# A change to a kernel

A Trainium2 kernel in raw Bass. Each change is traced through the code before it is run; then its result is given, and at the end why.

## The inputs

The reference program's inputs, by name, type and shape:

~~~text
x: float32 [1250, 768]
src: int32 [20000]
dst: int32 [20000]
edge_type_34: int32 [20000]
L0_gnn_W1: float32 [768, 768]
L0_gnn_b1: float32 [768]
L0_gnn_W2: float32 [768, 768]
L0_gnn_b2: float32 [768]
L1_gnn_W_rel: float32 [34, 768, 768]
L1_gnn_W_root: float32 [768, 768]
L1_gnn_b_rgcn: float32 [768]
L1_gnn_W_gcn: float32 [768, 768]
L1_gnn_b_gcn: float32 [768]
L2_gnn_W1: float32 [768, 768]
L2_gnn_att_src1: float32 [768]
L2_gnn_att_dst1: float32 [768]
L2_gnn_b1: float32 [768]
L2_gnn_W2: float32 [768, 768]
L2_gnn_att_src2: float32 [768]
L2_gnn_att_dst2: float32 [768]
L2_gnn_b2: float32 [768]
L3_gnn_W: float32 [768, 768]
L3_gnn_b: float32 [768]
~~~

## The kernel

This version passes the check below. Parts that the changes do not touch are left out, as marked.

~~~python
from contextlib import ExitStack
import concourse.bass as bass
from concourse import mybir
P = 128
F32 = mybir.dt.float32
F32R = mybir.dt.float32r
I32 = mybir.dt.int32
U16 = mybir.dt.uint16
BF16 = mybir.dt.bfloat16
ALU = mybir.AluOpType
ACT = mybir.ActivationFunctionType
AX = mybir.AxisListType
ds = bass.ds
FAR = 1.0e30
# ... lines 15 to 17 left out
QUAD = 4
LAND = 2 * QUAD
PAIRS = LAND // 2
RING = 4
# ... lines 22 to 24 left out
        self.const = sem("pre_const")
        self.zeros = sem("pre_zeros")
        self.rows = sem("pre_rows")
# ... lines 28 to 32 left out
        self.eq_done = sem("pre_eq_done")
        self.recs = sem("pre_recs")
        self.rec_ready = sem("pre_rec_ready")
        self.rec_copy = sem("pre_rec_copy")
        self.chain = sem("pre_chain")
class AdjSems:
    def __init__(self, sem):
        self.self_hot = sem("adj_self_hot")
        self.hot = sem("adj_hot")
        self.mm = sem("adj_mm")
        self.evac = sem("adj_evac")
        self.turned = sem("adj_turned")
        self.copied = sem("adj_copied")
        self.inv = sem("adj_inv")
        self.root = sem("adj_root")
        self.deg_max = sem("adj_deg_max")
        self.deg_turned = sem("adj_deg_turned")
        self.low_ctl = sem("adj_low_ctl")
        self.dinv = sem("adj_dinv")
# ... lines 52 to 62 stand in the diff
        self.got = [sem(f"rel_got{k}") for k in range(RING)]
        self.ready = sem("rel_ready")
        self.wgot = [sem(f"rel_wgot{k}") for k in range(RING)]
        self.copied = sem("rel_copied")
        self.whigh = sem("rel_whigh")
        self.h_back = sem("rel_h_back")
        self.turned = sem("rel_turned")
        self.high = sem("rel_high")
        self.low = sem("rel_low")
        self.mm = sem("rel_mm")
# ... lines 73 to 77 left out
        self.copied = sem("sum_copied")
        self.turned = sem("sum_turned")
        self.high = sem("sum_high")
        self.low = sem("sum_low")
        self.mm = sem("sum_mm")
# ... lines 83 to 86 left out
        self.ofree = sem("sum_ofree")
# ... lines 88 to 92 left out
        self.turned = sem(f"{name}_turned")
# ... lines 94 to 99 left out
        self.chain = sem(f"{name}_chain")
# ... lines 101 to 103 left out
        self.copied, self.turned, self.high, self.low, self.mm, self.ohigh, self.ofree = sems
        self.first, self.last = first, first + tiles
class Aggregation:
    def __init__(self, sem, name, sems, first, tiles, residual, normed, attention):
        self.high, self.low, self.mm, self.ofree = sems
        self.first, self.last = first, first + tiles
# ... lines 110 to 119 left out
def gnn_stack(nc, A, out):
    x, src, dst, rel = A["x"], A["src"], A["dst"], A["edge_type_34"]
    N, D = x.shape
    E = src.shape[0]
    NR = A["L1_gnn_W_rel"].shape[0]
    KB = D // P
    KG = KB // 2
    HF = D // 2
    NT = -(-N // P)
    NP = NT * P
    EC = -(-E // P)
    ECP = -(-(EC + QUAD - 1) // QUAD) * QUAD
    EFULL = E // P
    ELAST = E - EFULL * P
    CH = 2 * NR + (E - 1) // P
    CH = -(-CH // RING) * RING
    RC = CH + 1
    RIN = RC + RING + 1
# ... lines 138 to 140 left out
    x_state = nc.dram_tensor("x_state", (NP, D), F32).ap()
    h_table = nc.dram_tensor("h_table", (NP, D), F32).ap()
    records = nc.dram_tensor("records", (P * RC, 3), I32).ap()
# ... lines 144 to 146 left out
    with ExitStack() as ctx:
        def sb(name, shape, dt):
            return ctx.enter_context(nc.sbuf_tensor(name, shape, dt))
        def sem(name):
            return ctx.enter_context(nc.semaphore(name))
        adj = sb("adj", [P, NT, NP], U16)
        h_act = sb("h_act", [P, NT, D], F32)
        xw = sb("xw", [P, 2, NT, D + 2], F32R)
        w_a = sb("w_a", [P, 2, KB, D], F32R)
        land = sb("land", [P, KB + 4, D], F32)
        w_raw, rows = land[:, 0:KB, :], land[:, KB:KB + 4, :]
        y_ring = land[:, 0:LAND, :]
        agg_w = sb("agg_w", [P, 2, NT, P], F32R)[:]
        h_t = sb("h_t", [P, 2, KB, P], F32R)
        bias = rows[:, 3, :]
        iota_n = sb("iota_n", [P, NP], U16)
        ident = sb("ident", [P, P], F32)
        ones = sb("ones", [P, P], F32)
        ident_bf = sb("ident_bf", [P, P], BF16)
        consts = sb("consts", [P, 3], F32)
# ... lines 167 to 174 stand in the diff
        ctl_quad = sb("ctl_quad", [1, NT + 1], I32)
        ctl_col = sb("ctl_col", [1, NT], I32)
        ctl_low = sb("ctl_low", [1, 1], I32)
        deg = sb("deg", [P, NT], F32)
        dinv = sb("dinv", [P, NT], F32)
        att = sb("att", [P, 2, NT], F32)
        att_two = sb("att_two", [P, 2, 1], F32)
        seg_max = sb("seg_max", [P, 2, NT], F32)
# ... lines 183 to 187 left out
        small = bias[:, 0:8 * n_small].rearrange("p (a n) -> p a n", a=8)
# ... lines 189 to 191 left out
        w_slot = [w_a[:], w_b]
        x_ring = h_act[:, NT - RING:NT, :]
        y_part = xw[:, :, 0:LAND, 0:D]
        h_flat = h_act[:].rearrange("p t d -> p (t d)")
        rows_flat = rows.rearrange("p a d -> p (a d)")
        raw_flat = w_raw.rearrange("p k d -> p (k d)")
# ... lines 198 to 210 stand in the diff
        logit = [rows_flat[:, g * (NP // 2):(g + 1) * (NP // 2)].rearrange("p (s d) -> p s d", d=P) for g in range(2)]
        agg_flat = agg_f.rearrange("p a s d -> p (a s d)")
        low_best = raw_flat[:, 0:NP]
        att_junk = [raw_flat[:, 2 * NP + k * D:2 * NP + (k + 1) * D] for k in range(2)]
        pen = raw_flat[:, NP:NP + NP // 2].bitcast(BF16).rearrange("p (u n) -> p u n", u=2)
        xtile = rows[:, 2, :]
        att_rows = [xtile, bias]
# ... lines 218 to 225 stand in the diff
        stage_b = rows_flat[0:32, 3 * P:6 * P].bitcast(I32).rearrange("p (a n) -> p a n", a=3)
        float_a = rows_flat[:, 6 * P:9 * P].rearrange("p (a n) -> p a n", a=3)
        float_b = rows_flat[0:32, 9 * P:12 * P].rearrange("p (a n) -> p a n", a=3)
        col_up = rows_flat[:, 12 * P:12 * P + ECP]
        col_down = rows_flat[:, 12 * P + ECP:12 * P + 2 * ECP]
        work0 = 54 * P
        work_i = h_flat[:, work0:work0 + ECP].bitcast(I32)
        work_f = h_flat[:, work0 + ECP:work0 + 2 * ECP]
        col_no = h_flat[:, work0 + 2 * ECP:work0 + 3 * ECP]
        before = h_flat[:, work0 + 3 * ECP:work0 + 3 * ECP + P]
        ps = ctx.enter_context(nc.psum_tensor("ps", [P, 8, 512], F32))
        ps_flat = ps[:].rearrange("p b n -> p (b n)")
        turn_bank = (0, 1, 6)
        def turn_out(k):
# ... lines 240 to 245 stand in the diff
            return ap.rearrange("p (h n) -> p h n", h=2)
        LIST = ["L0a", "L0b"] + ["rel"] * NR + ["root", "L1", "L2a", "L2b", "L3"]
        w_no = {n: LIST.index(n) for n in ("L0a", "L0b", "rel", "root", "L1", "L2a", "L2b", "L3")}
        w_land = [sem(f"w_land{h}") for h in range(2)]
        bias_land = sem("bias_land")
        BIAS_ORDER = ("L0a", "L0b", "sum", "L1", "L2a", "L2b", "L3")
        w_high = sem("w_high")
        w_low = sem("w_low")
# ... lines 254 to 260 stand in the diff
        C = AdjSems(sem)
        LN = NormSems(sem)
        STAGES = ("L0a", "L0b", "L1", "L2a", "L2b", "L3")
        t_sems = [sem(f"t_{n}") for n in ("copied", "turned", "high", "low", "mm", "ohigh", "ofree")]
        g_sems = [sem(f"g_{n}") for n in ("high", "low", "mm", "ofree")]
        RESID = ("L0b", "L1", "L2b", "L3")
        T = {n: Transform(t_sems, i * NT, NT) for i, n in enumerate(STAGES)}
        G = {n: Aggregation(sem, "g" + n, g_sems, i * NT, NT, n in RESID, n != "L3", n in ("L2a", "L2b"))
             for i, n in enumerate(STAGES)}
        S = {n: ScoreSems(sem, "s" + n) for n in ("L2a", "L2b")}
        R = RelSems(sem)
# ... lines 272 to 275 left out
        BIAS = {"L0a": "L0_gnn_b1", "L0b": "L0_gnn_b2", "L1": "L1_gnn_b_gcn", "L2a": "L2_gnn_b1", "L2b": "L2_gnn_b2",
                "L3": "L3_gnn_b"}
        DENSE = {"L0a": "L0_gnn_W1", "L0b": "L0_gnn_W2", "root": "L1_gnn_W_root", "L1": "L1_gnn_W_gcn",
                 "L2a": "L2_gnn_W1", "L2b": "L2_gnn_W2", "L3": "L3_gnn_W"}
        BH = NT // 2
        def tile_pairs(eng, body):
            with eng.Fori(0, NT // 2 - 1) as i:
                for u in range(2):
                    body(2 * i + u, u, True, True)
            body(NT - 2, 0, True, False)
            body(NT - 1, 1, False, False)
# ... lines 287 to 289 left out
        def quads(eng, t):
            q0, q1 = bounds(eng, ctl_quad, t, QMAX)
            return q0, q1, eng.value_load(ctl_col[0:1, ds(t, 1)], min_val=0, max_val=EC - 1)
        def column(c0, q, q0, k, last=ECP - 1):
            return nc.s_assert_within(c0 + q * QUAD + k - q0 * QUAD, 0, last,
                                      skip_runtime_bounds_check_because="a tile's quads end within the padded columns")
# ... lines 296 to 299 left out
        def tile_rows(ap, t):
            return ap[:, ds(t, 1), :].rearrange("p a d -> p (a d)")
        def landed(q, k):
            return y_ring[:, ds(q % 2 * QUAD + k, 1), :].rearrange("p a d -> p (a d)")
        def part(a, q, k):
            return y_part[:, a, ds(q % 2 * QUAD + k, 1), :].rearrange("p a d -> p (a d)")
        def score_row(t, which):
# ... lines 307 to 312 stand in the diff
            for a, v in enumerate((src, dst, rel)):
                sp.dma_start(stage_b[0:EFULL - P, a, :], v[P * P:EFULL * P].rearrange("(j i) -> j i", i=P))\
# ... lines 315 to 320 stand in the diff
            sp.dma_start(message_rows[:, EC:ECP, :], zero_rows)\
              .then_inc(x_ready, 16)
# ... lines 323 to 331 stand in the diff
                    half_weights(h, w)
            def bias_row(name, after, count):
                sp.wait_ge(after, count)
                sp.dma_start(bias, A[name].rearrange("(a d) -> a d", a=1).broadcast_to([P, D])).then_inc(bias_land, 16)
            def residual_tiles(n):
                g = G[n]
                if n not in S:
                    sp.wait_ge(T[n].turned, KG * T[n].last)
                    sp.dma_start(x_place(n, 0), x_state[0:P, :]).then_inc(x_land[0], 16)
                def one(t, u, more, _):
# ... lines 342 to 351 left out
                    if n != "L3":
                        sp.dma_start(x_state[ds(t * P, P), :], xtile).then_inc(g.xout, 16)
# ... lines 354 to 356 left out
                        sp.dma_start(out[t * P:N, :], xtile[0:LASTROWS, :]).then_inc(g.xout, 16)
                    if n == "L0b":
                        sp.wait_ge(g.table, 16 * t)
                        sp.wait_ge(g.act, t + 1)
                        sp.dma_start(h_table[ds(t * P, P), :], tile_rows(h_act, t)).then_inc(g.table, 16)
                tile_pairs(sp, one)
# ... lines 363 to 384 stand in the diff
            dense_weights(w_no["rel"], w_rel[0])
            residual_tiles("L0b")
            with sp.Fori(1, NR) as r:
                for h in range(2):
                    sp.wait_ge(w_low, r * 2 + (w_no["rel"] * 2 - 1 + h))
                    sp.dma_start(w_raw[:, 3 * h:3 * h + 3, :],
                                 w_rel[ds(r, 1), 3 * h * P:3 * (h + 1) * P, :].rearrange("a (k p) d -> p (a k) d", p=P))\
                      .then_inc(w_land[h], 16)
            dense_weights(w_no["root"], A[DENSE["root"]])
            sp.wait_ge(w_low, 2 * (w_no["root"] + 1))
# ... lines 395 to 412 left out
            residual_tiles("L1")
# ... lines 414 to 428 left out
            residual_tiles("L3")
        @block.gpsimd
        def _(pool):
# ... lines 432 to 446 left out
            pool.iota(col_up, pattern=[[1, ECP]], base=1, channel_multiplier=0,
                      allow_small_or_imprecise_dtypes=True).then_inc(pre.const, 1)
            pool.iota(col_down, pattern=[[-1, ECP]], base=ECP, channel_multiplier=0,
                      allow_small_or_imprecise_dtypes=True).then_inc(pre.const, 1)
            pool.wait_ge(pre.const, 11)
            pool.affine_select(out=ident[:], in_=ident[:], compare_op=ALU.not_equal, fill=1.0, base=0,
                               pattern=[[-1, P]], channel_multiplier=1).then_inc(pre.const, 1)
            pool.affine_select(out=before[:], in_=before[:], compare_op=ALU.is_gt, fill=0.0, base=0,
                               pattern=[[1, P]], channel_multiplier=-1).then_inc(pre.const, 1)
            pool.memset(rec_init[:, :, 0:2], 0).then_inc(pre.const, 1)
            pool.iota(rec_init[:, :, 2:3], pattern=[[0, RIN // 2], [P, 2], [1, 1]], base=ECP * P, channel_multiplier=1).then_inc(pre.const, 1)
# ... lines 458 to 479 stand in the diff
            pool.memset(rec_in[:, RC:RIN, 0:2], 0).then_inc(R.addr, 1)
            pool.dma_start(rec_in[:, 0:RC, :], records.rearrange("(p c) w -> p c w", p=P)).then_inc(rec_back, 16)
            pool.wait_ge(rec_back, 16)
            def gather(c, k, copies):
                pool.tensor_copy(gather_at[:, k, :], rec_in[:, ds(c, 1), 0:2].rearrange("p a w -> p (a w)"))\
                    .then_inc(R.addr, 1)
                pool.wait_ge(R.addr, copies)
                pool.sem_inc(turn_taken, 1)
                pool.indirect_dma_start(out=x_ring[:, k, :], out_offset=None, in_=h_table,
                                        in_offset=bass.IndirectOffsetOnAxis(gather_at[:, k, 0:1], 0)).then_inc(R.got[k], 16)
            def gather_weight(k):
                pool.indirect_dma_start(out=w_at[:, k:k + 1], out_offset=None, in_=inv_table,
                                        in_offset=bass.IndirectOffsetOnAxis(gather_at[:, k, 1:2], 0)).then_inc(R.wgot[k], 16)
# ... lines 493 to 533 left out
        def _(act):
            def split_high(n, slot, after, count):
                act.wait_ge(after, count)
                for h in range(2):
                    act.wait_ge(w_land[h], n * 16 + 16)
                    act.activation(w_slot[slot][:, 0, 3 * h:3 * h + 3, :], w_raw[:, 3 * h:3 * h + 3, :], ACT.Copy)\
                       .then_inc(w_high, 1)
# ... lines 541 to 547 left out
            def transform(n):
                s = T[n]
                turn_high(s, s.first, False)
                def one(t, u, more, _):
                    if more:
                        turn_high(s, t + (s.first + 1), True)
                    act.wait_ge(s.mm, KG * t + KG * (s.first + 1))
                    act.activation(halves(tile_rows(xw[:, 0, :, 0:D], t)), acc_out(u), ACT.Copy,
                                   scale=dinv[:, ds(t, 1)] if n not in S else 1.0).then_inc(s.ohigh, 1)
                    if n in S:
                        act.wait_ge(S[n].kept, t + 1)
                        act.wait_ge(S[n].best, 2 * t)
                        for k in range(2):
                            act.activation(pen[:, k, :], adj[:, ds(t, 1), k * (NP // 2):(k + 1) * (NP // 2)]
                                           .rearrange("p a n -> p (a n)"), ACT.Relu,
                                           bias=consts[:, 1:2], scale=-FAR).then_inc(S[n].pen, 1)
                tile_pairs(act, one)
            def root_and_relu(s, t, root):
                if root:
                    act.wait_ge(s.stat, t + 1)
                    act.activation(mv[:, 2:3], mv[:, 1:2], ACT.Sqrt, bias=consts[:, 0:1]).then_inc(s.root, 1)
                act.wait_ge(s.norm, t + 1)
                act.activation(tile_rows(h_act, t), tile_rows(h_act, t), ACT.Relu).then_inc(s.act, 1)
# ... lines 571 to 585 left out
            def agg_gat(n, following):
                g, s = G[n], S[n]
                def weights(t, busy):
                    act.wait_ge(s.row, t + 1)
                    for k in range(2):
                        if busy:
                            act.wait_ge(g.low, 2 * t + (2 * g.first + k - 1))
                        for b in range(BH):
                            ins = act.activation(logit[k][:, b, :], score_row(t, 0), ACT.Identity,
                                                 bias=att_s[:, BH * k + b:BH * k + b + 1])
# ... lines 596 to 599 left out
                    for k in range(2):
                        act.wait_ge(s.mask, 2 * t + (k + 1))
                        if busy:
                            act.wait_ge(g.mm, 2 * t + (2 * g.first + k - 1))
                        act.activation(agg_w[:, 0, BH * k:BH * (k + 1), :], logit[k], ACT.Copy).then_inc(g.high, 1)
                act.wait_ge(s.turned, 1)
                weights(0, False)
                split_high(w_no[following], 0, T[n].mm, KG * T[n].last)
                def one(t, u, more, _):
                    if more:
# ... lines 610 to 630 stand in the diff
            split_high(w_no["rel"], 0, T["L0b"].mm, KG * T["L0b"].last)
            agg_gcn("L0b")
            act.sem_inc(R.yout, 2)
            act.wait_ge(G["L0b"].mm, 2 * G["L0b"].last)
            def rel_split(r, slot, first):
                for p in range(first, first + 2):
                    act.wait_ge(w_land[p // 3], r * 16 + (w_no["rel"] * 16 + 16))
                    act.activation(w_slot[slot][:, 0, p, :], w_raw[:, p, :], ACT.Copy).then_inc(R.whigh, 1)
# ... lines 639 to 649 left out
            with act.Fori(0, NR // 2) as i:
                for u in range(2):
                    r = 2 * i + u
                    c0, c1 = bounds(act, ctl_rel, r, CH)
# ... lines 654 to 691 left out
        def _(dve):
            done = [0]
            def link(ins):
                done[0] += 1
                ins.then_inc(pre.chain, 1)
                dve.wait_ge(pre.chain, done[0])
            def split_low(n, slot):
                at = n if n <= w_no["rel"] else n - NR
                for h in range(2):
                    dve.wait_ge(w_high, at * 2 + (h + 1))
                    w = w_slot[slot]
                    dve.tensor_tensor(w[:, 1, 3 * h:3 * h + 3, :], w_raw[:, 3 * h:3 * h + 3, :],
                                      w[:, 0, 3 * h:3 * h + 3, :].bitcast(F32), ALU.subtract).then_inc(w_low, 1)
# ... lines 705 to 709 left out
            def transform(n):
                s = T[n]
                def copy(t, u):
                    dve.tensor_copy(rows[:, u, :], tile_rows(h_act, t)).then_inc(s.copied, 1)
                copy(0, 0)
                copy(1, 1)
                turn_low(s, s.first)
                if n in S:
                    dve.memset(low_best, 4.0 * FAR).then_inc(S[n].kept, 1)
                    dve.wait_ge(S[n].att_row, 32)
                def one(t, u, more, two):
                    if more:
                        turn_low(s, t + (s.first + 1))
                    if two:
                        dve.wait_ge(s.turned, KG * t + KG * (s.first + 1))
                        copy(t + 2, u)
                    dve.wait_ge(s.ohigh, t + (s.first + 1))
                    ins = dve.scalar_tensor_tensor(
                        halves(tile_rows(xw[:, 1, :, 0:D], t)), acc_out(u), 1.0 if n in S else dinv[:, ds(t, 1)],
                        halves(tile_rows(xw[:, 0, :, 0:D], t).bitcast(F32)), ALU.mult, ALU.subtract)
                    if n in S:
                        dve.wait_ge(S[n].kept, t + 1)
                        dve.sem_inc(turn_taken, 1)
                        for k in range(2):
                            ins = dve.tensor_tensor_reduce(halves(att_junk[k]), acc_out(u), halves(att_rows[k]),
                                                           1.0, 0.0, ALU.mult, ALU.add, att_two[:, k, :])
                    ins.then_inc(s.ofree, 1)
                    if n in S:
                        dve.wait_ge(s.ofree, t + (s.first + 3))
                        dve.tensor_copy(att[:, :, ds(t, 1)], att_two[:]).then_inc(S[n].kept, 1)
                        dve.wait_ge(S[n].kept, t + 2)
                        dve.wait_ge(S[n].best, 2 * t)
                        for k in range(2):
                            at = slice(k * (NP // 2), (k + 1) * (NP // 2))
# ... lines 744 to 751 stand in the diff
                dve.bn_stats(stats[:, 1, :], xtile[:, HF:D]).then_inc(s.chain, 1)
                dve.wait_ge(s.chain, wait_chain + 1)
                dve.sem_inc(turn_taken, 1)
                dve.bn_aggr(mv[:, 0:2], stats[:].rearrange("p a b -> p (a b)")).then_inc(s.stat, 1)
                dve.wait_ge(s.root, t + 1)
                dve.reciprocal(mv[:, 3:4], mv[:, 2:3]).then_inc(s.chain, 1)
                dve.wait_ge(s.chain, wait_chain + 2)
                dve.wait_ge(s.stat, t + 1)
                dve.tensor_scalar(tile_rows(h_act, t), xtile, mv[:, 0:1], mv[:, 3:4], ALU.subtract, ALU.mult)\
                   .then_inc(s.norm, 1)
            def finish(n, t, u):
                g = G[n]
                dve.wait_ge(g.mm, 2 * t + 2 * (g.first + 1))
                scale = dinv[:, ds(t, 1)]
                if n in S:
                    dve.reciprocal(mv[:, 4:5], ps[:, 3 + 2 * u, HF:HF + 1]).then_inc(g.chain, 1)
                    dve.wait_ge(g.chain, (3 * t if n in RESID else t) + 1)
                    scale = mv[:, 4:5]
                ins = dve.scalar_tensor_tensor(halves(tile_rows(h_act, t)), acc_out(u), scale, halves(bias),
# ... lines 771 to 803 left out
            def agg_gat(n, following):
# ... lines 805 to 834 left out
                dve.wait_ge(bias_land, 16 * (BIAS_ORDER.index(n) + 1))
                def one(t, u, more, two):
                    if more:
                        weights(t + 1, two)
                    finish(n, t, u)
                tile_pairs(dve, one)
            dve.wait_ge(pre.const, 16)
            dve.tensor_copy(ident_bf[:], ident[:]).then_inc(pre.floats, 1)
            dve.wait_ge(pre.rows, 48)
# ... lines 844 to 849 stand in the diff
            link(dve.tensor_copy(work_i, edge[:, 1, :]))
            link(dve.tensor_scalar(work_i, work_i, 7, None, ALU.arith_shift_right))
            link(dve.tensor_copy(work_f, work_i))
            tile_of = work_f.unsqueeze(1).broadcast_to([P, NT, ECP])
            link(dve.tensor_tensor(eq_tile, tile_of, col_no[:, 0:NT].unsqueeze(2).broadcast_to([P, NT, ECP]), ALU.is_equal))
            for k, cols in enumerate((col_up, col_down)):
                link(dve.tensor_tensor(eq_work, eq_tile, cols.unsqueeze(1).broadcast_to([P, NT, ECP]), ALU.mult))
                ins = dve.tensor_reduce(small[:, 0, NT * k:NT * (k + 1)], eq_work, AX.X, ALU.max)
# ... lines 858 to 915 left out
            dve.tensor_copy(lane_f, lane_i)
            link(dve.tensor_copy(chunk_f, chunk_i))
            link(dve.scalar_tensor_tensor(lane_f, lane_f, float(RC), chunk_f, ALU.mult, ALU.add))
            link(dve.tensor_scalar(chunk_f, edge[:, 2, :], 0.0, consts[:, 2:3], ALU.is_lt, ALU.mult))
            dve.tensor_tensor(rec_out[:, :, 0], lane_f, chunk_f, ALU.add)
            dve.tensor_scalar(rec_out[:, :, 1], edge[:, 0, :], 0.0, None, ALU.max)
# ... lines 922 to 962 stand in the diff
            transform("L0b")
            split_low(w_no["rel"], 0)
            agg_gcn("L0b")
            def quad_columns():
                q_first, q_base, q_delta = att[0:1, 0, :], att[0:1, 1, :], seg_max[0:1, 0, :]
                dve.wait_ge(R.addr, 1)
# ... lines 969 to 990 left out
            def rel_split(r, slot, first):
                w = w_slot[slot]
                for p in range(first, first + 2):
                    dve.wait_ge(R.whigh, r * KB + (p + 1 - KB))
                    ins = dve.tensor_tensor(w[:, 1, p, :], w_raw[:, p, :], w[:, 0, p, :].bitcast(F32), ALU.subtract)
# ... lines 996 to 1062 left out
        def _(pe):
# ... lines 1064 to 1068 left out
            def products(s, t, g, w, acc, stop):
                pe.wait_ge(s.low, KG * t + (g + 1))
                for k in (2 * g, 2 * g + 1):
                    for a, b in ((0, 0), (0, 1), (1, 0)):
                        for h in range(2):
                            ins = pe.matmul(acc(h), h_t[:, a, k, :], w[:, b, k, h * HF:(h + 1) * HF],
                                            start=(k == 0 and a == 0 and b == 0),
                                            stop=(stop and k == KB - 1 and a == 1), skip_group_check=True)
                ins.then_inc(s.mm, 1)
            def transform(n):
                s = T[n]
                pe.wait_ge(w_low, 2 * (w_no[n] + 1))
                pe.wait_ge(s.copied, s.first + 1)
                turn(s, rows[:, 0, :])
                def one(t, u, more, _):
                    for g in range(KG):
                        if g == 0:
                            pe.wait_ge(s.ofree, t + (s.first + 1))
                        products(s, t + s.first, g, w_a, lambda h: ps[:, 2 + 2 * u + h, 0:HF], True)
                        if g == 0 and more:
                            pe.wait_ge(s.copied, t + (s.first + 2))
                            pe.wait_ge(s.low, KG * t + KG * (s.first + 1))
                            turn(s, rows[:, 1 - u, :])
                tile_pairs(pe, one)
            def aggregate(n):
# ... lines 1094 to 1110 left out
                def one(t, u, more, _):
                    if gat and more:
                        rows_of_scores(t + 1)
                    for k in range(2):
# ... lines 1115 to 1117 left out
                        def block_products(b, parts):
                            for a, c in parts:
                                first, last = b == 0 and a == 0 and c == 0, b == NT - 1 and (gat and a == 1 or not gat and c == 1)
                                for h in range(2):
                                    wide = HF + (2 if gat and h == 1 else 0)
                                    ins = pe.matmul(ps[:, 2 + 2 * u + h, 0:wide], agg_w[:, a, b, :],
                                                    xw[:, c, b, h * HF:h * HF + wide], start=first, stop=last,
                                                    skip_group_check=True)
                            return ins
                        blocks = range(BH * k, BH * (k + 1))
                        if gat:
                            for b in blocks:
                                ins = block_products(b, ((0, 0), (0, 1), (1, 0)))
                        else:
# ... lines 1132 to 1135 left out
                            for b in blocks[1:]:
                                ins = block_products(b, ((0, 0), (0, 1)))
# ... lines 1138 to 1141 left out
            for a in range(3):
                pe.transpose(ps[:, 0, a * P:(a + 1) * P], float_a[:, a, :], ident[:])
                ins = pe.transpose(ps[:, 1, a * 32:(a + 1) * 32], float_b[:, a, :], ident[0:32, 0:32])
            ins.then_inc(pre.pe_step, 1)
            pe.wait_ge(pre.dve_step, 1)
            pe.transpose(ps[0:2 * NT, 2, 0:P], small[:, 0, 0:2 * NT], ident[:]).then_inc(pre.pe_step, 1)
            pe.wait_ge(pre.dve_step, 2)
            pe.matmul(ps[0:1, 3, 0:2 * NT], small[0:2 * NT, 1, 0:1], ident[0:2 * NT, 0:2 * NT], start=True, stop=True)\
              .then_inc(pre.pe_step, 1)
            pe.wait_ge(pre.dve_step, 3)
            own = small[:, 3, 0:NR]
# ... lines 1153 to 1184 stand in the diff
            def rel_acc(c):
                return lambda h: ps[:, ds(c % 2 * 2 + (2 + h), 1), 0:HF]
            pe.wait_ge(R.copied, 1)
            turn(R, rows[:, 0, :])
            with pe.Fori(0, NR // 2) as i:
                for u in range(2):
                    r = 2 * i + u
                    pe.wait_ge(w_low, r * 2 + 2 * (w_no["rel"] + 1))
                    pe.sem_inc(turn_taken, 1)
                    c0, c1 = bounds(pe, ctl_rel, r, CH)
# ... lines 1195 to 1251 left out
~~~

## The check

Each version is built for the chip and then run in the instruction-level simulator with its race detector on. The run must end, and the outputs must be finite and agree with the reference within bounds. A version can fail by a data race, a semaphore race, a deadlock, NaN or inf, wrong values, a read of memory that it has not written, or a refusal by the build. The simulator fills memory that was never written with NaN and refuses most reads of bytes that still belong to an earlier tile. The race detector takes semaphore waits and drains, with what follows from them, as order. Queue order serves between TensorE's matmuls and transposes, except in the row-tile case below; on another engine it does not order a compute instruction's write after an earlier compute instruction's read, whatever the distance. It also counts as data races, when nothing orders them, two engines on one PSUM bank and 32-partition quadrant, reads included; two matmuls from different row tiles of one tiling mode into one bank and quadrant; and two Pool instructions in which different Q7 cores both read or both write the same 16 partitions, the cores being counted from each operand's start partition. A wait on an engine's compute instruction covers its earlier compute instructions. Most reads of SBUF or PSUM bytes last written under another tensor's name are refused, padding included.

## Change 1, to the kernel above

~~~diff
--- before.py
+++ after.py
@@ -52,11 +52,13 @@
         self.chain = sem("adj_chain")
 class NormSems:
     def __init__(self, sem):
-        self.stat = sem("ln0_stat")
+        self.chain = sem("ln0_chain")
+        self.read = sem("ln0_read")
         self.root = sem("ln0_root")
-        self.norm = sem("ln0_norm")
+        self.rstd = sem("ln0_rstd")
+        self.x = sem("ln0_x")
         self.act = sem("ln0_act")
-        self.chain = sem("ln0_chain")
+        self.raw = sem("ln0_raw")
 class RelSems:
     def __init__(self, sem):
         self.addr = sem("rel_addr")
@@ -167,8 +169,8 @@
         node_of = sb("node_of", [P, NT], F32)
         edge = sb("edge", [P, 3, ECP], F32)
         rec_out = sb("rec_out", [P, ECP, 4], I32)
-        rec_stage = sb("rec_stage", [P, 4, 4], I32)
-        gather_at, scatter_at = rec_stage[:, :, 0:2], rec_stage[:, :, 2:3]
+        rec_stage = sb("rec_stage", [P, 8, 4], I32)
+        gather_at, scatter_at = rec_stage[:, 0:RING, 0:2], rec_stage[:, 0:RING, 2:3]
         w_at = sb("w_at", [P, RING], F32)
         ctl_rel = sb("ctl_rel", [1, NR + 2], I32)
         ctl_half = sb("ctl_half", [1, 2], I32)
@@ -198,13 +200,17 @@
         n_eq = NR * ECP
         QMAX = NT * (ECP // QUAD)
         rec_in = rows_flat[:, D:D + 3 * RIN].bitcast(I32).rearrange("p (c w) -> p c w", w=3)
-        rec_init = raw_flat[:, n_eq // 2:n_eq // 2 + 3 * RIN].bitcast(I32).rearrange("p (c w) -> p c w", w=3)
+        adj_flat = adj[:].rearrange("p s d -> p (s d)")
+        rec_init = adj_flat[:, n_eq:n_eq + 6 * RIN].bitcast(I32).rearrange("p (c w) -> p c w", w=3)
+        x_at = -(-(n_eq + 6 * RIN) // 64) * 64
+        x_in = adj_flat[:, x_at:x_at + 4 * D].bitcast(F32).rearrange("p (u d) -> p u d", u=2)
+        x_mean, x_dev, x_rstd, x_shift = att[:, 0, :], att[:, 1, :], seg_max[:, 0, :], seg_max[:, 1, :]
         run_count = h_flat[:, 0:n_eq]
-        eq_rel = raw_flat[:, 0:n_eq // 2].bitcast(BF16)
+        eq_rel = adj_flat[:, 0:n_eq].bitcast(BF16)
         eq_tile = h_flat[:, 0:NT * ECP].rearrange("p (t j) -> p t j", t=NT)
         eq_work = h_flat[:, NT * ECP:2 * NT * ECP].rearrange("p (t j) -> p t j", t=NT)
         ohw = P + NP + NR
-        oh = h_flat[:, n_eq:n_eq + ohw].bitcast(BF16).rearrange("p (u n) -> p u n", u=2)
+        oh = raw_flat[:, 0:2 * ohw].bitcast(BF16).rearrange("p (u n) -> p u n", u=QUAD)
         quad_col = rec_out[0:1, :, :].rearrange("p c w -> p (c w)")[:, 0:QMAX]
         quad_acc, quad_step = rows[0:1, 2, 0:QMAX], rows[0:1, 3, 0:QMAX]
         adj_t = rows_flat[:, 0:NP]
@@ -218,8 +224,8 @@
         def x_place(n, u):
             return xtile if n in ("L2a", "L2b") else rows[:, u, :]
         def x_count(n, t, u):
-            return t * 8 + (16 - 8 * u + ("", "L0b", "L1", "L3").index(n) * 8 * NT)
-        self_hot = rows_flat[:, NP:NP + (NP + NR) // 2].bitcast(BF16)
+            return t * 8 + (16 - 8 * u + (1 + ("L0b", "L1", "L3").index(n)) * 8 * NT)
+        zeros = rows_flat[:, NP:NP + 256].bitcast(BF16)
         diag = rows_flat[:, NP:NP + 2 * P]
         zero_rows = agg_flat[:, 0:3 * D].rearrange("p (r d) -> p r d", d=D)
         stage_a = rows_flat[:, 0:3 * P].bitcast(I32).rearrange("p (a n) -> p a n", a=3)
@@ -240,6 +246,12 @@
             return ps[:, turn_bank[k // 2], (k % 2) * P:(k % 2 + 1) * P]
         def turn_group(g):
             return ps[:, turn_bank[g], 0:2 * P]
+        def first_turn(k):
+            return ps[:, 3 + k // 2, (k % 2) * P:(k % 2 + 1) * P]
+        def first_group(g):
+            return ps[:, 3 + g, 0:2 * P].rearrange("p (k n) -> p k n", k=2)
+        first_acc = ps[:, 6:8, 0:HF]
+        turn_blocks = ((3, 0, 4), (4, 4, 8), (5, 8, NT))
         def acc_out(u):
             return ps[:, 2 + 2 * u:4 + 2 * u, 0:HF]
         def halves(ap):
@@ -254,7 +266,7 @@
         pre = EdgeSems(sem)
         x_land = [sem(f"x_land{u}") for u in range(2)]
         x_ready = sem("x_ready")
-        rec_slot = [sem(f"rec_slot{k}") for k in range(4)]
+        rec_set = [sem(f"rec_set{u}") for u in range(2)]
         rec_back = sem("rec_back")
         inv_store = sem("inv_store")
         turn_taken = sem("turn_taken")
@@ -307,6 +319,9 @@
             return ps_flat[:, ds(t % 2 * (6 * 512) + which * 512, P)]
         @block.sync
         def _(sp):
+            def half_weights(h, w):
+                sp.dma_start(w_raw[:, 3 * h:3 * h + 3, :], w[3 * h * P:3 * (h + 1) * P, :].rearrange("(k p) d -> p k d", p=P))\
+                  .then_inc(w_land[h], 16)
             for a, v in enumerate((src, dst, rel)):
                 sp.dma_start(stage_a[:, a, :], v[0:P * P].rearrange("(j i) -> j i", i=P)).then_inc(pre.rows, 16)
             sp.wait_ge(pre.pads, 1)
@@ -315,6 +330,8 @@
                   .then_inc(pre.rows2, 16)
                 sp.dma_start(stage_b[EFULL - P:EFULL - P + 1, a, 0:ELAST], v[EFULL * P:E].rearrange("(j i) -> j i", j=1))\
                   .then_inc(pre.rows2, 16)
+            for h in range(2):
+                half_weights(h, A[DENSE["L0a"]])
             sp.dma_start(x_state[0:N, :], x).then_inc(x_ready, 16)
             sp.wait_ge(pre.zeros, 1)
             sp.dma_start(x_state[N:NP, :], zero_rows[0:NP - N, 0, :]).then_inc(x_ready, 16)
@@ -323,9 +340,6 @@
             sp.dma_start(message_rows[ELAST:P, EC - 1:EC, :], zero_rows[ELAST:P, 0:1, :]).then_inc(x_ready, 16)
             sp.wait_ge(pre.const, 16)
             sp.dma_start(records.rearrange("(p c) w -> p c w", p=P), rec_init[:, 0:RC, :]).then_inc(pre.recs, 16)
-            def half_weights(h, w):
-                sp.dma_start(w_raw[:, 3 * h:3 * h + 3, :], w[3 * h * P:3 * (h + 1) * P, :].rearrange("(k p) d -> p k d", p=P))\
-                  .then_inc(w_land[h], 16)
             def dense_weights(n, w):
                 for h in range(2):
                     sp.wait_ge(w_low, 2 * n - 1 + h)
@@ -363,22 +377,18 @@
                 sp.wait_ge(g.xout, 16 * NT)
                 if n == "L0b":
                     sp.wait_ge(g.table, 16 * NT)
-            sp.wait_ge(pre.eq_done, 1)
-            sp.wait_ge(pre.recs, 16)
-            for h in range(2):
-                half_weights(h, A[DENSE["L0a"]])
+            sp.wait_ge(x_ready, 16 * 4)
+            for t in range(NT):
+                if t >= 2:
+                    sp.wait_ge(LN.read, t - 1)
+                sp.dma_start(x_in[:, t % 2, :], x_state[t * P:(t + 1) * P, :]).then_inc(x_land[t % 2], 16)
+            sp.wait_ge(pre.rec_ready, 1)
+            sp.dma_start(h_act[:], x_state.rearrange("(t p) d -> p t d", p=P)).then_inc(LN.x, 16)
             sp.wait_ge(C.inv, NT)
             sp.dma_start(inv_table.rearrange("(t p r) a -> p t (r a)", p=P, r=NR), inv_cnt).then_inc(inv_store, 16)
-            sp.wait_ge(x_ready, 16 * 4)
-            sp.wait_ge(C.turned, NT)
-            for u in range(2):
-                sp.dma_start(rows[:, 1 + u, :], x_state[u * P:(u + 1) * P, :]).then_inc(x_land[u], 16)
-            with sp.Fori(1, NT // 2) as i:
-                for u in range(2):
-                    sp.wait_ge(LN.norm, 2 * i + (u - 1))
-                    sp.dma_start(rows[:, 1 + u, :], x_state[ds(i * (2 * P) + u * P, P), :]).then_inc(x_land[u], 16)
             sp.wait_ge(inv_store, 16)
             bias_row(BIAS["L0a"], C.dinv, 1)
+            sp.wait_ge(C.evac, NT)
             dense_weights(w_no["L0b"], A[DENSE["L0b"]])
             bias_row(BIAS["L0b"], G["L0a"].ofree, G["L0a"].last + 2)
             w_rel = A["L1_gnn_W_rel"]
@@ -458,22 +468,23 @@
             pool.iota(rec_out[:, :, 3:4], pattern=[[P, ECP], [1, 1]], base=0, channel_multiplier=1).then_inc(pre.const, 1)
             pool.wait_ge(pre.recs, 16)
             pool.wait_ge(pre.rec_ready, 1)
-            def put(j, k, turn):
-                pool.wait_ge(rec_slot[k], 16 * turn)
+            def put(j, u, n, turn):
+                pool.wait_ge(rec_set[u], 64 * turn)
                 pool.sem_inc(turn_taken, 1)
-                pool.tensor_copy(rec_stage[:, k, :], rec_out[:, ds(j, 1), :].rearrange("p a w -> p (a w)"))\
-                    .then_inc(pre.rec_copy, 1)
-                pool.wait_ge(pre.rec_copy, j + 1)
+                pool.tensor_copy(rec_stage[:, 4 * u:4 * u + n, :], rec_out[:, ds(j, n), :]).then_inc(pre.rec_copy, 1)
+                pool.wait_ge(pre.rec_copy, 2 * turn + (u + 1))
                 pool.sem_inc(turn_taken, 1)
-                pool.indirect_dma_start(out=records, out_offset=bass.IndirectOffsetOnAxis(rec_stage[:, k, 0:1], 0),
-                                        in_=rec_stage[:, k, 1:4], in_offset=None).then_inc(rec_slot[k], 16)
-            with pool.Fori(0, (EC - 1) // 4) as i:
-                for k in range(4):
-                    put(4 * i + k, k, i)
-            for j in range((EC - 1) // 4 * 4, EC):
-                put(j, j % 4, j // 4)
-            for k in range(4):
-                pool.wait_ge(rec_slot[k], 16 * len(range(k, EC, 4)))
+                for k in range(4 * u, 4 * u + n):
+                    pool.indirect_dma_start(out=records, out_offset=bass.IndirectOffsetOnAxis(rec_stage[:, k, 0:1], 0),
+                                            in_=rec_stage[:, k, 1:4], in_offset=None).then_inc(rec_set[u], 16)
+            eights, rest = EC // 8, EC % 8
+            with pool.Fori(0, eights) as i:
+                for u in range(2):
+                    put(8 * i + 4 * u, u, 4, i)
+            for u, n in enumerate((min(rest, 4), rest - min(rest, 4))):
+                if n:
+                    put(8 * eights + 4 * u, u, n, eights)
+                pool.wait_ge(rec_set[u], 64 * eights + 16 * n)
             pool.wait_ge(inv_store, 16)
             pool.wait_ge(G["L0b"].table, 16 * NT)
             pool.wait_ge(G["L0b"].xout, 16 * NT)
@@ -610,21 +621,61 @@
                         weights(t + 1, True)
                     root_and_relu(g, t, n in RESID)
                 tile_pairs(act, one)
+            split_high(w_no["L0a"], 0, pre.const, 16)
+            for t in range(NT):
+                xt = x_in[:, t % 2, :]
+                act.wait_ge(x_land[t % 2], 16 * (t // 2 + 1))
+                act.activation(xw[:, 0, 0, 0:D], xt, ACT.Copy, scale=-1.0 / D, accum_out=x_mean[:, t:t + 1]).then_inc(LN.chain, 1)
+                act.wait_ge(LN.chain, t + 1)
+                act.activation(xw[:, 0, 1, 0:D], xt, ACT.Square, bias=x_mean[:, t:t + 1], accum_out=x_dev[:, t:t + 1])\
+                   .then_inc(LN.read, 1)
+            act.wait_ge(LN.read, NT)
+            act.activation(x_rstd, x_dev, ACT.Sqrt, bias=consts[:, 0:1], scale=1.0 / D).then_inc(LN.root, 1)
+            F = T["L0a"]
+            def evacuate(t):
+                q1 = act.value_load(ctl_quad[0:1, ds(t + 1, 1)], min_val=0, max_val=QMAX)
+                act.wait_ge(C.mm, q1 * QUAD + QUAD)
+                act.wait_ge(C.turned, 3 * t)
+                act.activation(adj_t, ps_flat[:, 0:NP], ACT.Copy, accum_out=deg[:, ds(t, 1)]).then_inc(C.evac, 1)
+            def first_relu(t):
+                act.activation(tile_rows(h_act, t), tile_rows(h_act, t), ACT.Relu, bias=x_shift[:, ds(t, 1)],
+                               scale=x_rstd[:, ds(t, 1)]).then_inc(LN.act, 1)
+            def first_high(t, busy):
+                for g in range(KG):
+                    act.wait_ge(F.turned, KG * t + (g + 1))
+                    if busy:
+                        act.wait_ge(F.mm, KG * t + (g + 1 - KG))
+                    act.activation(h_t[:, 0, 2 * g:2 * g + 2, :], first_group(g), ACT.Copy).then_inc(F.high, 1)
+            def raw_out(t):
+                act.wait_ge(F.mm, KG * t + KG)
+                act.activation(halves(tile_rows(h_act, t)), first_acc, ACT.Copy).then_inc(LN.raw, 1)
+            def turned_out(t):
+                for k, (bank, b0, b1) in enumerate(turn_blocks):
+                    act.wait_ge(C.turned, 3 * t + (k + 1))
+                    act.activation(adj[:, b0:b1, ds(t * P, P)], ps[:, bank, 0:(b1 - b0) * P].rearrange("p (s d) -> p s d", d=P),
+                                   ACT.Copy).then_inc(C.copied, 1)
             act.wait_ge(pre.tile_ctl, 2)
-            act.wait_ge(pre.const, 16)
-            with act.Fori(0, NT) as t:
-                q1 = act.value_load(ctl_quad[0:1, ds(t + 1, 1)], min_val=0, max_val=QMAX)
-                act.wait_ge(C.mm, q1 * QUAD + 2)
-                act.wait_ge(C.turned, t)
-                act.activation(adj_t, ps_flat[:, 0:NP], ACT.Copy, accum_out=deg[:, ds(t, 1)]).then_inc(C.evac, 1)
-                act.wait_ge(C.turned, t + 1)
-                act.activation(adj[:, :, ds(t * P, P)], ps_flat[:, 3 * 512:3 * 512 + NP].rearrange("p (s d) -> p s d", d=P),
-                               ACT.Copy).then_inc(C.copied, 1)
+            evacuate(0)
+            act.wait_ge(LN.x, 16)
+            act.wait_ge(LN.rstd, 1)
+            first_relu(0)
+            first_high(0, False)
+            act.wait_ge(pre.recs, 16)
+            turned_out(0)
+            for t in range(1, NT):
+                first_relu(t)
+            with act.Fori(1, NT) as t:
+                evacuate(t)
+                first_high(t, True)
+                raw_out(t - 1)
+                turned_out(t)
+            raw_out(NT - 1)
             act.wait_ge(C.evac, NT)
             act.activation(small[:, 7, 0:NT], deg[:], ACT.Sqrt).then_inc(C.root, 1)
-            split_high(w_no["L0a"], 0, C.evac, NT)
-            tile_pairs(act, lambda t, u, more, _: root_and_relu(LN, t, True))
-            transform("L0a")
+            act.wait_ge(C.dinv, 1)
+            with act.Fori(0, NT) as t:
+                act.activation(tile_rows(xw[:, 0, :, 0:D], t), tile_rows(h_act, t), ACT.Copy, scale=dinv[:, ds(t, 1)])\
+                   .then_inc(F.ohigh, 1)
             split_high(w_no["L0b"], 0, T["L0a"].mm, KG * T["L0a"].last)
             agg_gcn("L0a")
             transform("L0b")
@@ -744,8 +795,6 @@
                             dve.wait_ge(S[n].pen, 2 * t + (k + 1))
                             dve.scalar_tensor_tensor(low_best[:, at], pen[:, k, :], att_s[:, ds(t, 1)], low_best[:, at],
                                                      ALU.subtract, ALU.min).then_inc(S[n].best, 1)
-                if n == STAGES[0]:
-                    dve.sem_inc(s.ofree, 2)
                 tile_pairs(dve, one)
             def normalize(s, t, xtile, wait_chain):
                 dve.bn_stats(stats[:, 0, :], xtile[:, 0:HF])
@@ -844,6 +893,7 @@
             dve.tensor_copy(float_a, stage_a).then_inc(pre.floats, 1)
             dve.wait_ge(pre.rows2, 96)
             dve.tensor_copy(float_b, stage_b).then_inc(pre.floats, 1)
+            split_low(w_no["L0a"], 0)
             dve.wait_ge(pre.pe_step, 1)
             dve.tensor_copy(edge[:, :, 0:P], ps[:, 0, 0:3 * P].rearrange("p (a n) -> p a n", a=3))
             link(dve.tensor_copy(edge[:, :, P:ECP], ps[:, 1, 0:96].rearrange("p (a n) -> p a n", a=3)))
@@ -922,41 +972,53 @@
             link(dve.scalar_tensor_tensor(work_f, edge[:, 1, :], float(NR), edge[:, 2, :], ALU.mult, ALU.add))
             dve.tensor_scalar(rec_out[:, :, 2], work_f, 0.0, None, ALU.max).then_inc(pre.rec_ready, 1)
             dve.wait_ge(pre.rec_ready, 1)
-            link(dve.memset(self_hot[:, NP:NP + NR], 0.0))
+            dve.memset(zeros, 0.0).then_inc(C.self_hot, 1)
+            dve.wait_ge(LN.root, 1)
+            link(dve.reciprocal(x_rstd, x_rstd))
+            dve.tensor_tensor(x_shift, x_mean, x_rstd, ALU.mult).then_inc(LN.rstd, 1)
+            F = T["L0a"]
             with dve.Fori(0, NT) as t:
-                dve.wait_ge(C.turned, t)
-                dve.tensor_scalar(self_hot[:, 0:NP], iota_n[:], node_of[:, ds(t, 1)], None, ALU.is_equal)\
-                   .then_inc(C.self_hot, 1)
                 q0, q1, c0 = quads(dve, t)
                 with dve.Fori(q0, q1) as q:
-                    for k in range(QUAD):
+                    def source(k):
                         j = column(c0, q, q0, k)
-                        o = oh[:, k % 2]
-                        dve.wait_ge(C.mm, q * QUAD + (k + 1))
-                        dve.tensor_scalar(o[:, 0:P], iota_n[:, ds(t * P, P)], edge[:, 1, ds(j, 1)], None, ALU.is_equal)
-                        dve.tensor_scalar(o[:, P:P + NP], iota_n[:], edge[:, 0, ds(j, 1)], None, ALU.is_equal)
-                        dve.tensor_scalar(o[:, P + NP:ohw], iota_n[:, 0:NR], edge[:, 2, ds(j, 1)], None, ALU.is_equal)\
-                           .then_inc(C.hot, 1)
+                        return dve.tensor_scalar(oh[:, k, P:P + NP], iota_n[:], edge[:, 0, ds(j, 1)], None, ALU.is_equal)
+                    j = column(c0, q, q0, 0, ECP - QUAD)
+                    dve.wait_ge(C.mm, q * QUAD + 1)
+                    source(0)
+                    dve.wait_ge(C.mm, q * QUAD + QUAD)
+                    dve.tensor_tensor(oh[:, :, 0:P], iota_n[:, ds(t * P, P)].unsqueeze(1).broadcast_to([P, QUAD, P]),
+                                      edge[:, 1, ds(j, QUAD)].unsqueeze(2).broadcast_to([P, QUAD, P]), ALU.is_equal)
+                    dve.tensor_tensor(oh[:, :, P + NP:ohw], iota_n[:, 0:NR].unsqueeze(1).broadcast_to([P, QUAD, NR]),
+                                      edge[:, 2, ds(j, QUAD)].unsqueeze(2).broadcast_to([P, QUAD, NR]), ALU.is_equal)\
+                       .then_inc(C.hot, 1)
+                    for k in range(1, QUAD):
+                        source(k).then_inc(C.hot, 1)
+                dve.wait_ge(LN.act, t + 1)
+                dve.wait_ge(F.turned, KG * t)
+                dve.tensor_copy(rows[:, 2, :], tile_rows(h_act, t)).then_inc(F.copied, 1)
                 dve.wait_ge(C.evac, t + 1)
                 inv = tile_rows(inv_cnt, t)
                 dve.tensor_scalar(inv, ps_flat[:, NP:NP + NR], 1.0, None, ALU.max).then_inc(C.chain, 1)
                 dve.wait_ge(C.chain, t + 1)
                 dve.sem_inc(turn_taken, 1)
                 dve.reciprocal(inv, inv).then_inc(C.inv, 1)
+                for g in range(KG):
+                    dve.wait_ge(F.high, KG * t + (g + 1))
+                    dve.tensor_tensor(h_t[:, 1, 2 * g:2 * g + 2, :], first_group(g), h_t[:, 0, 2 * g:2 * g + 2, :].bitcast(F32),
+                                      ALU.subtract).then_inc(F.low, 1)
             dve.wait_ge(C.root, 1)
             dve.tensor_reduce(small[:, 6, 0:1], deg[:], AX.X, ALU.max).then_inc(C.deg_max, 1)
+            dve.reciprocal(dinv[:], small[:, 7, 0:NT]).then_inc(C.dinv, 1)
             dve.wait_ge(C.deg_turned, 1)
             dve.tensor_reduce(small[0:1, 5, 0:1], ps[0:1, 7, 0:P], AX.X, ALU.max).then_inc(C.deg_max, 1)
             dve.wait_ge(C.deg_max, 2)
             dve.tensor_scalar(ctl_low[:], small[0:1, 5, 0:1], float(HIGH_EXACT), None, ALU.is_gt).then_inc(C.low_ctl, 1)
-            dve.reciprocal(dinv[:], small[:, 7, 0:NT]).then_inc(C.dinv, 1)
-            split_low(w_no["L0a"], 0)
-            def first_norm(t, u, more, _):
-                dve.wait_ge(x_land[u], x_count("", t, u))
-                normalize(LN, t, rows[:, 1 + u, :], 2 * t)
-            tile_pairs(dve, first_norm)
-            dve.wait_ge(LN.act, NT)
-            transform("L0a")
+            dve.sem_inc(F.ofree, 2)
+            with dve.Fori(0, NT) as t:
+                dve.wait_ge(F.ohigh, t + 1)
+                dve.scalar_tensor_tensor(tile_rows(xw[:, 1, :, 0:D], t), tile_rows(h_act, t), dinv[:, ds(t, 1)],
+                                         tile_rows(xw[:, 0, :, 0:D], t).bitcast(F32), ALU.mult, ALU.subtract).then_inc(F.ofree, 1)
             split_low(w_no["L0b"], 0)
             agg_gcn("L0a")
             dve.wait_ge(G["L0a"].act, NT)
@@ -1153,32 +1215,51 @@
             pe.matmul(ps[:, 4, 0:NR], before[:], own, start=True, stop=True, skip_group_check=True)
             pe.matmul(ps[:, 4, 64:64 + NR], ones[:], own, start=True, stop=True, skip_group_check=True).then_inc(pre.pe_step, 1)
             cuts = [(0, 512), (512, 1024), (1024, NP + NR)]
+            F = T["L0a"]
             pe.wait_ge(pre.rec_ready, 1)
-            pe.sem_inc(C.mm, 2)
-            with pe.Fori(0, NT) as t:
-                pe.wait_ge(C.self_hot, t + 1)
+            pe.wait_ge(C.self_hot, 1)
+            pe.sem_inc(C.mm, QUAD)
+            def first_products(t):
+                pe.wait_ge(LN.raw, t)
+                for g in range(KG):
+                    products(F, t, g, w_a, lambda h: ps[:, 6 + h, 0:HF], True)
+            def count_tile(t, first):
                 pe.wait_ge(C.evac, t)
                 pe.wait_ge(C.inv, t)
                 for lo, hi in cuts:
-                    pe.matmul(ps_flat[:, lo:hi], ident_bf[:], self_hot[:, lo:hi], start=True, stop=False, skip_group_check=True)
-                pe.sem_inc(turn_taken, 1)
+                    pe.matmul(ps_flat[:, lo:hi], ident_bf[:], zeros[:, 0:hi - lo], start=True, stop=False, skip_group_check=True)
+                pe.matmul(ps_flat[:, ds(t * P, P)], ident_bf[:], ident_bf[:], start=False, stop=False, skip_group_check=True)
                 q0, q1 = bounds(pe, ctl_quad, t, QMAX)
                 with pe.Fori(q0, q1) as q:
                     for k in range(QUAD):
                         pe.wait_ge(C.hot, q * QUAD + (k + 1))
                         for lo, hi in cuts:
-                            ins = pe.matmul(ps_flat[:, lo:hi], oh[:, k % 2, 0:P], oh[:, k % 2, P + lo:P + hi],
+                            ins = pe.matmul(ps_flat[:, lo:hi], oh[:, k, 0:P], oh[:, k, P + lo:P + hi],
                                             start=False, stop=True, skip_group_check=True)
                         ins.then_inc(C.mm, 1)
+                pe.wait_ge(F.copied, t + 1)
+                pe.wait_ge(F.low, KG * t)
+                pe.wait_ge(C.copied, 3 * t)
+                for g in range(KG):
+                    for k in (2 * g, 2 * g + 1):
+                        ins = pe.transpose(first_turn(k), rows[:, 2, k * P:(k + 1) * P], ident[:])
+                    ins.then_inc(F.turned, 1)
+                if not first:
+                    first_products(t - 1)
                 pe.wait_ge(C.evac, t + 1)
-                pe.wait_ge(C.copied, t)
-                for b in range(NT):
-                    ins = pe.transpose(ps_flat[:, 3 * 512 + b * P:3 * 512 + (b + 1) * P], adj_t[:, b * P:(b + 1) * P], ident[:])
-                ins.then_inc(C.turned, 1)
-            pe.wait_ge(C.copied, NT)
+                for k, (bank, b0, b1) in enumerate(turn_blocks):
+                    pe.wait_ge(F.low, KG * t + (k + 1))
+                    for b in range(b0, b1):
+                        ins = pe.transpose(ps[:, bank, (b - b0) * P:(b - b0 + 1) * P], adj_t[:, b * P:(b + 1) * P], ident[:])
+                    ins.then_inc(C.turned, 1)
+            count_tile(0, True)
+            with pe.Fori(1, NT) as t:
+                count_tile(t, False)
+            first_products(NT - 1)
+            pe.wait_ge(C.copied, 3 * NT)
+            pe.wait_ge(LN.raw, NT)
             pe.wait_ge(C.deg_max, 1)
             pe.transpose(ps[0:1, 7, 0:P], small[:, 6, 0:1], ident[:]).then_inc(C.deg_turned, 1)
-            transform("L0a")
             aggregate("L0a")
             transform("L0b")
             aggregate("L0b")
~~~

### Trace

1. The diff, in order.
- NormSems: `stat`, `norm` dropped; `read`, `rstd`, `x`, `raw` added.
- `rec_stage` grows from 4 to 8 slots; `gather_at`, `scatter_at` use the first RING.
- `rec_init`, `eq_rel` move from `raw_flat` to `adj_flat`; new `x_in` in `adj_flat`; statistics in `att`/`seg_max`; `oh` moves to `raw_flat` with four slots.
- `x_count` is rewritten; `self_hot` becomes `zeros`.
- New views on PSUM banks 3 to 7 (`first_turn`, `first_acc`, `turn_blocks`).
- `rec_slot[4]` becomes `rec_set[2]`.
- SP: L0a weights loaded early; x statistics tiles; one load of `h_act`; L0b weights behind `C.evac`.
- Pool: `put` copies four columns and issues four scatters.
- ACT: statistics, evacuation, relu, L0a high parts and outputs fused with adjacency.
- DVE: quads in four slots, L0a low parts, and `C.dinv` raised earlier.
- PE: zero plus identity seed, L0a transposes and products inside the counting loop.

2. Overlays in `adj_flat`. `eq_rel` takes 0 to n_eq, `rec_init` the next 6*RIN, and `x_in` starts at a rounded offset after both, so the three are disjoint. Does `turned_out(0)` overwrite something live? ACT has waited on `LN.read` NT (its own reads of `x_in`), on `LN.rstd`, which DVE raises after its edge work on `eq_rel`, and on `pre.recs` 16 (the records DMA read `rec_init`). Closed by those three waits.

3. `oh` over `w_raw`. L0a weights land there; `split_high` reads them, and DVE's `split_low` waits `w_high`. DVE's later `link` waits cover its own reads before the first `source(0)`. L0b weights are loaded behind `C.evac, NT`; the last evacuation waits `q1 * QUAD + QUAD`, that is the seed QUAD plus every counted chunk, so all reads of `oh` are done.

4. Slot reuse in `oh`. For q=0, `C.mm` must be 1 and then 4; the seed is 4, so both pass. For q=1, `source(0)` waits 5, which is chunk 0 of q=0 finished, and it writes only slot 0's source part. The broad writes of `oh[:, :, 0:P]` wait 8, all four chunks. PE waits `C.hot` q*4+k+1, and DVE raises it once after the relation part, then once for each k=1..3. Counts agree.

5. Statistics. ACT accumulates -x/D, waits `LN.chain`, then accumulates (x-mean)^2. SP reuses slot t%2 after `LN.read` t-1, which is tile t-2's last reader. The square root gives the deviation, DVE's linked reciprocal follows, and shift is -mean*rstd. The relu of x*rstd+shift is the normalised value. `x_land` receives NT/2 increments of 16 per slot, or 8*NT, matching the offset in `x_count` for L0b. This holds.

6. `h_act` load. SP waits `pre.rec_ready` 1, raised by DVE's last record write, so the scratch reads through `h_flat` are finished. `first_relu` waits `LN.x` 16.

7. PSUM in the counting loop. Counts use banks 0 to 2. For t=0, PE writes first transposes to banks 3, 4 and 5, raising `F.turned` 1, 2, 3. ACT reads group g, raises `F.high`, DVE then reads it and raises `F.low`. The adjacency transpose of block k waits `F.low` KG*t+k+1, so that bank is free. For t=1, new first transposes wait `C.copied` 3 and `F.low` 3. Banks 6 and 7 are rewritten by `first_products(t-1)` after `LN.raw` t-1; the last round waits NT-1. DVE reads the relation counts in bank 2 only after `C.evac` t+1. No bank pair is open here.

8. Does the loop cycle? DVE's copy at tile t needs `LN.act` t+1; tile 0's relu is issued before ACT waits for `F.turned` 1, and the others precede the ACT loop. ACT's `evacuate(t)` needs only counts; `first_high(t)` needs PE's transposes, placed before PE waits `C.evac` t+1. `first_high` waits `F.mm` 3(t-1)+g+1, supplied by `first_products(t-1)`, whose `F.low` values come from tile t-1. No cycle.

9. Missing `w_low` wait in `first_products`. `products` waits `F.low`, raised by DVE after `split_low`, and that waited on `w_high`. The weights are covered.

10. Pool scatter. A full set gives 4*16 = 64, and `put` at turn i waits 64*i, so `rec_stage` is reused only after all four landed. `rec_copy` at set u of turn i is 2*i+u+1. The final waits equal 64*eights+16*n. This also closes.

11. The tail. DVE now runs
`dve.tensor_reduce(small[:, 6, 0:1], deg[:], AX.X, ALU.max).then_inc(C.deg_max, 1)`,
`dve.reciprocal(dinv[:], small[:, 7, 0:NT]).then_inc(C.dinv, 1)`,
and only then waits `C.deg_turned`, writes `small[0:1, 5, 0:1]`, waits `C.deg_max` 2, and reads that value for `ctl_low`. Formerly the `C.dinv` increment came after the `ctl_low` instruction. Who relies on it? SP: `bias_row(BIAS["L0a"], C.dinv, 1)`, whose DMA writes all of `bias`. The view is `small = bias[:, 0:8 * n_small]`, so rows 5, 6 and 7 of `small` lie inside the destination.

12. Is the DMA ordered after those accesses by another wait? SP's preceding waits are `LN.x`'s source `pre.rec_ready`, `C.inv` NT and `inv_store` 16. All concern earlier events. `C.dinv` 1 covers DVE's earlier write of row 6 and its read of row 7. It does not cover the PE transpose reading `small[:, 6, 0:1]`, which waits for `C.deg_max` 1, `C.copied` 3*NT and `LN.raw` NT and raises `C.deg_turned`. Nor does it cover DVE's later write and read of `small[0:1, 5, 0:1]`. Neither PE nor DVE waits on `bias_land` before them in the printed lines; had DVE waited for the landing, its maximum would be read from bias data instead.

13. The pairs are therefore open: SP DMA write of `bias` against PE read of row 6, against DVE write of row 5, and against DVE read of row 5. The Trainium skill's architecture overview says engines are independent and synchronise only through semaphores; no semaphore joins these. The DMA's latency does not supply an order.

14. The remaining output scaling. ACT waits `C.dinv`, which follows `C.root` and hence `raw_out(NT-1)`. DVE's low part waits `F.ohigh` t+1. The initial `F.ofree` 2 plus NT keeps the sum that `bias_row` for L0b expects. This part closes.

15. Weighing. The counting loop, overlays and counters hold as printed. The advance of `C.dinv` releases the bias load while the degree maximum still lives in the same bytes. That missing order exists on every schedule, and the detector goes by semaphores. Wrong values could come from a clobbered maximum, but the unordered access is met first. The forecast is a data race between the L0a bias DMA and the PE/DVE accesses to `small`.

Verdict before the run: it fails with a data race (chance of passing: 4 in 100).

### Result

The version failed with a data race.

~~~text
RaceCondition: Single-core race (core 0)
WRITE(land) without proper synchronization with prior op READ(land) which is PE instruction #1123, but this WRITE is only synchronized with PE instructions through #1122. The current op is SDMA packets on HWDGE queue of SP (qSPDynamicHW) engines 0,1,2,3,4,5,6,7,8,9,10,11,12,13,14,15 (#28 on engine 0).
Prior Instruction I-6338 :  PE Matmult wait:S[adj_deg_max]>=1 out=[dt.float32@ps_set+3584:[[4096, 1], [1, 128]]] in=[dt.float32@ident_set:[[128, 128], [1, 128]], dt.float32@land_set+7152:[[7680, 128], [1, 1]]] start_tensor_calc=True stop_tensor_calc=True is_transpose=True tile_size=(128, 32) tile_position=(0, 0)  update:S[adj_deg_turned]++1
Current Instruction I-96 :  SP DMACopy wait:S[adj_dinv]>=1 out=[dt.float32@land_set+6912:[[7680, 128], [1, 768]]] in=[dt.float32@in_L0_gnn_b1_set:[[0, 128], [1, 768]]] queue=qSPDynamicHW mode=Copy oob_is_err=True cce_op=AluOpType.bypass single_packet=False ant_dge_precooked=True  update:S[bias_land]+=16
~~~

## Trying a fix

Steps 11 to 13 found it: PE #1123 reads `small[:, 6, 0:1]` at `land` offset 7152, inside the 768 elements from 6912 that SP I-96 writes after `adj_dinv` 1. `C.low_ctl` orders the load after every `small` access and keeps the early reciprocal.

~~~diff
--- before.py
+++ after.py
@@ -388,5 +388,5 @@
             sp.dma_start(inv_table.rearrange("(t p r) a -> p t (r a)", p=P, r=NR), inv_cnt).then_inc(inv_store, 16)
             sp.wait_ge(inv_store, 16)
-            bias_row(BIAS["L0a"], C.dinv, 1)
+            bias_row(BIAS["L0a"], C.low_ctl, 1)
             sp.wait_ge(C.evac, NT)
             dense_weights(w_no["L0b"], A[DENSE["L0b"]])
~~~

The `C.low_ctl` increment sits on DVE's last read of `small`. DVE waited for `C.deg_turned` before it, so PE's read is covered, and its earlier read of row 7 is covered too. No cycle appears, since neither PE's transpose nor DVE's tail waits for the bias. The count 1 rests on `C.low_ctl` likely having no other increment. The remaining risk is a fault later in the run that this race hid. Chance of passing: 86 in 100.

The patched version passed the check.

The run confirms that `C.low_ctl` closes the reported race and that no further fault shows in the simulator; the patched version was not run on a chip. The patch cures the fault and keeps the early reciprocal. It gives up the bias load's early start, and the L0b weight loads, which SP issues after it, now also stand behind `C.low_ctl`. The try's single increment of `C.low_ctl` rested partly on left-out lines. Moving the reciprocal back behind `ctl_low` is another place to mend, untested.

## Why change 1 failed

A DMA write must be ordered after every earlier access to its bytes by an engine, PE's read and DVE's accesses here; the Trainium skill's architecture overview says engines synchronise only through semaphores, and the wait on `C.dinv` no longer followed from those accesses. Before the change, the reciprocal stood after the `ctl_low` instruction, so `C.dinv` covered both engines' reads. A chip can be harmed too: the load may overwrite the degree maxima before PE reads them, giving a wrong `ctl_low`, or DVE's later write to row 5 may spoil the landed bias.

The trace in hindsight. The forecast was right. Steps 11 to 13 decided it, and step 13's first pair is the one reported. Its DVE pairs on row 5 are not named by the message; the patched version orders them through `C.low_ctl`.

Step 14 is false in "keeps the sum that `bias_row` for L0b expects": that line waits on `G["L0a"].ofree`, another semaphore. `F.ofree` at NT + 2 serves PE's wait in `transform("L0b")`.

Step 8 is false in "`evacuate(t)` needs only counts": it also has `act.wait_ge(C.turned, 3 * t)`, met by the previous tiles, so its conclusion of no cycle stands.

Step 12 is false in "its maximum would be read from bias data instead": DVE itself writes `small[0:1, 5, 0:1]` from PSUM just before it reads it, so a DVE wait for the landing before that write would leave the read value as DVE wrote it, and the write would spoil the landed bias. Bias data could enter the maximum through PE's read of row 6.

The pass of the patched version supports, in the simulator, the closures of steps 2 to 10.

To carry over. When an instruction that raises a semaphore is moved earlier on its engine, list every waiter on that semaphore and check which later reads and writes, on other engines too, its old position covered, aliased views included.
